# A change to a kernel

A Trainium2 kernel in Tile. Each change is traced through the code before it is run; then its result is given, and at the end why.

## The inputs

From the reference program:

~~~python
kernel_name = 'mk_adaln_attn_ffn_d2_seqx_r4_903e4a'
~~~

The reference program's inputs, by name, type and shape:

~~~text
x: float32 [8, 512, 256]
cond_1024: float32 [8, 256]
L0_cond_weight: float32 [1, 256, 256, 1]
L0_attn_adj_rows: int32 [32768]
L0_attn_adj_cols: int32 [32768]
L0_attn_adj_vals: float32 [32768]
L0_attn_wq: float32 [256, 64]
L0_attn_wk: float32 [256, 64]
L0_attn_wv_w: float32 [256, 256]
L0_attn_wv_b: float32 [256]
L0_attn_qkv_w: float32 [256, 1536]
L0_attn_out_w: float32 [512, 256]
L0_attn_out_b: float32 [256]
L0_attn_conv_w: float32 [8, 1, 33, 1]
L0_cond2_Wx: float32 [256, 1024]
L0_cond2_Wh: float32 [256, 1024]
L0_cond2_b: float32 [1024]
L0_ffn_Wq: float32 [256, 1024]
L0_ffn_bq: float32 [1024]
L0_ffn_Wk: float32 [256, 1024]
L0_ffn_bk: float32 [1024]
L0_ffn_Wv: float32 [256, 1024]
L0_ffn_bv: float32 [1024]
L0_ffn_Wr: float32 [256, 16]
L0_ffn_br: float32 [16]
L0_ffn_Wo: float32 [256, 256]
L0_ffn_bo: float32 [256]
L1_cond_base_up: float32 [256, 256]
L1_cond_base_down: float32 [256, 256]
L1_cond_ln_gamma: float32 [256]
L1_cond_ln_beta: float32 [256]
L1_cond_W1: float32 [256, 256]
L1_cond_bias1: float32 [256]
L1_cond_W2: float32 [256, 8192]
L1_cond_bias2: float32 [8192]
L1_attn_norm_weight: float32 [256]
L1_attn_w_qkv: float32 [3072, 256]
L1_attn_w_out: float32 [256, 1024]
L1_attn_persist_mem: float32 [16, 4, 64]
L1_cond2_Wx: float32 [256, 256]
L1_cond2_Wh: float32 [256, 256]
L1_cond2_b: float32 [256]
L1_ffn_gate_w: float32 [256, 16]
L1_ffn_gate_b: float32 [16]
L1_ffn_shared_wg: float32 [256, 128]
L1_ffn_shared_wu: float32 [256, 128]
L1_ffn_shared_wd: float32 [128, 256]
L1_ffn_experts_wg: float32 [16, 256, 128]
L1_ffn_experts_wu: float32 [16, 256, 128]
L1_ffn_experts_wd: float32 [16, 128, 256]
~~~

## The kernel

This version passes the check below. Parts that the changes do not touch are left out, as marked.

~~~python
from contextlib import ExitStack
from itertools import islice
import numpy as np
import concourse.bass as bass
import concourse.tile as tile
from concourse import mybir
from concourse.masks import make_causal_mask, make_identity
F32 = mybir.dt.float32
I32 = mybir.dt.int32
U32 = mybir.dt.uint32
AF = mybir.ActivationFunctionType
ALU = mybir.AluOpType
AX = mybir.AxisListType
PSUM = bass.MemoryType.PSUM
DRAM = bass.MemoryType.DRAM
P = 128
B = 8
S = 512
D = 256
E = 32768
NEG = -1.0e30
GT = 16
ORDERED = {mybir.EngineType.PE, mybir.EngineType.DVE, mybir.EngineType.Activation}
class State:
    def __init__(self, tc, inp, es):
# ... lines 26 to 28 left out
        self.ident = c.tile([P, P], F32, name="ident")
        make_identity(nc, self.ident)
# ... lines 31 to 41 left out
        with tc.tile_pool(name="c_ps", bufs=1, space=PSUM) as ps:
            pt = ps.tile([P, 2, B], F32, name="pt")
            for k in range(2):
                nc.tensor.transpose(pt[:, k, :], self.cond[:, k * P : (k + 1) * P], self.ident[:B, :B])
            nc.vector.tensor_copy(self.condT, pt)
            ph = ps.tile([P, 2, B], F32, name="ph")
            for k in range(2):
                nc.tensor.transpose(ph[:, k, :], condp[:, k * P : (k + 1) * P], self.ident[:B, :B])
            nc.vector.tensor_copy(self.h0T, ph)
    def pool(self, es, name, bufs=1, space=None):
        if space is None:
            return es.enter_context(self.tc.tile_pool(name=name, bufs=bufs))
        return es.enter_context(self.tc.tile_pool(name=name, bufs=bufs, space=space))
def bcast_rows(ap, parts, dims, offset=0):
    return bass.AP(ap.tensor, ap.offset + offset, [[0, parts]] + [list(d) for d in dims])
def load_kp(nc, pool, src, name, n, k=2, eng=None):
    t = pool.tile([P, k, n], F32, name=name)
    (eng or nc.sync).dma_start(out=t, in_=src.rearrange("(k p) n -> p k n", p=P))
# ... lines 60 to 72 left out
def nystrom(K, early, denseT, xgT):
    nc, inp = K.nc, K.inp
    ident, ones = K.ident, K.ones
    mm = nc.tensor.matmul
    H, PR, M = 8, 4, 64
    with ExitStack() as es:
# ... lines 79 to 82 left out
        ps = K.pool(es, "n_ps", 2, PSUM)
        pq = K.pool(es, "n_pq", 1, PSUM)
        pv = K.pool(es, "n_pv", 2, PSUM)
        pp = K.pool(es, "n_po", 2, PSUM)
        pt_ = K.pool(es, "n_pt", 1, PSUM)
        qkvw, outw, toep, pooled = early.qkvw, early.outw, early.toep, early.pooled
        eyes = npool.tile([P, PR, M], F32, name="eyes")
        for hh in range(2):
            r = slice(hh * 64, hh * 64 + 64)
            for pr in range(PR):
                nc.gpsimd.tensor_copy(eyes[r, pr, :], ident[r, r])
        eye = npool.tile([P, 3, PR, M], F32, name="eye")
        for n, f in enumerate((7.0, 15.0, 13.0)):
# ... lines 96 to 104 left out
        for pr in range(PR):
            for dst, base, sc in ((qlT, 0, 1.0 / 64.0), (klT, 512, 1.0 / 8.0)):
# ... lines 107 to 109 left out
                nc.scalar.activation(dst[:, pr, :], pl, AF.Copy, scale=sc)
# ... lines 111 to 114 left out
        for pr in range(PR):
            p2 = pp.tile([P, B, M], F32, name="p2", tag="po")
# ... lines 117 to 133 left out
        for i in range(2):
            nc.tensor.transpose(pm[:, i, :], mx[:, i : i + 1], ident)
# ... lines 136 to 179 left out
        for pr in range(PR):
            for dst, base, sc in ((kT, 512, 1.0), (qT, 0, 1.0 / 8.0)):
# ... lines 182 to 184 left out
                nc.scalar.activation(dst[:, pr, :], pl, AF.Copy, scale=sc)
# ... lines 186 to 192 left out
        for pr in range(PR):
# ... lines 194 to 204 left out
            for c in range(4):
                nc.tensor.transpose(pt3[:, c, :], e3[:, c * P : (c + 1) * P], ident)
# ... lines 207 to 215 left out
        for c in range(4):
            a1 = sp.tile([P, PR, 2, M], F32, name="a1")
            mx1 = sp.tile([P, 2, PR], F32, name="mx1")
            p1 = [ps.tile([P, PR, M], F32, name="p1", tag="mm") for _ in range(2)]
# ... lines 220 to 233 left out
            for pr in range(PR):
                nc.tensor.transpose(pt1[:, pr, :], a1[:, pr].rearrange("p h m -> p (h m)"), ident)
# ... lines 236 to 240 left out
        for pr in range(PR):
            po = pp.tile([P, S], F32, name="po", tag="po")
            for j in range(4):
                lo, hi = max(0, j * P - 16), min(S, j * P + 144)
                at = lo - (j * P - 16)
                for hh in range(2):
                    h = 2 * pr + hh
                    r = slice(hh * 64, hh * 64 + 64)
                    mm(po[r, lo:hi], v[:, j, h * 64 : h * 64 + 64], toep[:, h, at : at + hi - lo], start=(j == 0), stop=False, skip_group_check=True)
            for hh in range(2):
                r = slice(hh * 64, hh * 64 + 64)
                mm(po[r, :], W2[r, pr, :], a1T[r, pr, :], start=False, stop=True, skip_group_check=True)
            nc.scalar.copy(oT[:, pr, :], po)
        for dc in range(2):
            pg = ps.tile([P, S], F32, name="pg", tag="mm")
            for pr in range(PR):
                mm(pg, outw[:, pr, dc * P : (dc + 1) * P], oT[:, pr, :], start=(pr == 0), stop=(pr == PR - 1))
            nc.vector.tensor_scalar(xgT[:, dc, :], pg, K.cols[:, dc : dc + 1], None, ALU.add)
def modulated(K, pool, dr, denseT):
    nc, inp = K.nc, K.inp
    ident, xT = K.ident, K.xT
    mm = nc.tensor.matmul
    with ExitStack() as es:
# ... lines 264 to 266 left out
        ps = K.pool(es, "a_ps", 5, PSUM)
        pq = K.pool(es, "a_pq", 2, PSUM)
        et = []
        wT = load_kp(nc, tp, inp["weightT"], "wT", 256, eng=nc.scalar)
# ... lines 271 to 277 left out
        for b in range(B):
            for dc in range(2):
                pt = ps.tile([P, 2, 2, P], F32, name="pt", tag="mm")
                for k in range(2):
                    for lh in range(2):
                        at = lh * 256 + dc * P
                        nc.tensor.transpose(pt[:, k, lh, :], et[b][:, k, at : at + P], ident)
# ... lines 285 to 300 left out
        nc.vector.tensor_copy(sel, ident[0:B, 0:B].unsqueeze(2).to_broadcast([B, B, P]))
        for b in range(B):
# ... lines 303 to 307 left out
            for dc in range(2):
                pd = ps.tile([P, 2, D], F32, name="pd", tag="mm")
                for lh in range(2):
                    at = lh * 256 + dc * P
                    for k in range(2):
                        mm(pd[:, lh, :], et[b][:, k, at : at + P], wn[:, k, :], start=(k == 0), stop=(k == 1))
# ... lines 314 to 321 left out
class Edges:
    G = 8
    NE = E // P
    NG = NE // G
    def __init__(self, K, es, dr):
        nc, inp = K.nc, K.inp
        self.K = K
# ... lines 329 to 334 left out
        with K.tc.tile_pool(name="x_i", bufs=1) as ip, K.tc.tile_pool(name="x_ps", bufs=1, space=PSUM) as ps:
# ... lines 336 to 343 left out
        self.wk = load_kp(nc, xp, inp["wk"], "wk", 64, eng=nc.gpsimd)
# ... lines 345 to 347 left out
    def indices(self, ip, ps):
        K, nc, inp, NE = self.K, self.K.nc, self.K.inp, self.NE
# ... lines 350 to 361 left out
        for j in range(2):
            nc.tensor.transpose(pt[:, j, :], cf[:, j * P : (j + 1) * P], K.ident)
        nc.vector.tensor_copy(cn.rearrange("p (j e) -> p j e", j=2), pt)
        nc.gpsimd.dma_start(out=self.order.rearrange("(j c p) -> c j p", j=2, p=P), in_=cn.rearrange("p (j e) -> p j e", j=2))
    def load(self, g):
        w = self.G * P
# ... lines 368 to 370 left out
    def sums(self, enc0, es, alpha):
        K, G, NG = self.K, self.G, self.NG
        nc, mm = K.nc, K.nc.tensor.matmul
        HG = G // 2
# ... lines 375 to 378 left out
        pk = K.pool(es, "x_pk", 2, PSUM)
        pt_ = K.pool(es, "x_pt", 2, PSUM)
        pu = K.pool(es, "x_pu", 1, PSUM)
# ... lines 382 to 389 left out
        def picks(g):
            oc[g] = []
            for j in range(4):
                t = op.tile([P, G * P], F32, name="oc", tag="oc")
# ... lines 394 to 397 left out
        for g in range(NG + 2):
            if g < NG:
                self.load(g + 2)
                p = pk.tile([P, HG * P], F32, name="pk", tag="pk")
                for j, t in enumerate(oc.pop(g)):
# ... lines 403 to 407 left out
            if g > 1:
                for j in range(HG):
                    for h in range(2):
                        c = (g - 2) * G + h * HG + j
# ... lines 412 to 416 left out
            if 0 < g <= NG:
                p = pt_.tile([P, HG, P], F32, name="pt", tag="pt")
                t = ks.pop(g - 1)
                for j in range(HG):
                    nc.tensor.transpose(p[:, j, :], t[:, j * P : (j + 1) * P], K.ident)
# ... lines 422 to 435 left out
        mm(pr, K.ones, qu, start=True, stop=True)
# ... lines 437 to 442 left out
def l0_attention(K, es, states):
    nc, tc, inp = K.nc, K.tc, K.inp
    xT = K.xT
    mm = nc.tensor.matmul
# ... lines 447 to 452 left out
    def gating(gp, pp):
        TT, STT = nc.vector.tensor_tensor, nc.vector.scalar_tensor_tensor
        for t in range(0, S, GT):
# ... lines 456 to 458 left out
            pv = pp.tile([P, S], F32, name="pv", tag="pv")[:, 0 : 2 * P].rearrange("p (k n) -> p k n", k=2)
# ... lines 460 to 481 left out
    with ExitStack() as e1:
# ... lines 483 to 485 left out
        with tc.tile_pool(name="n_pre", bufs=1) as pool:
            nystrom(K, modulated(K, pool, dr, denseT), denseT, xgT)
        hT, lw = states()
        pp = K.pool(es, "a_pv", 1, PSUM)
        rest = gating(gp, pp)
        with ExitStack() as e2:
            enc0 = K.pool(e2, "a_wv").tile([P, 2, S], F32, name="enc0")
            nc.vector.tensor_tensor(enc0, denseT[:, :, 0, :], xgT, ALU.add)
            with tc.manual_schedule(engines=ORDERED):
                for g, _ in enumerate(edges.sums(enc0, e2, alpha)):
# ... lines 496 to 499 left out
    for _ in range(5):
        next(rest)
    return hT, rest, weights, pp
def lstm_weights(K, wp):
    nc, inp = K.nc, K.inp
    wx = load_kp(nc, wp, inp["lstm_wx"], "wx", 1024)
    wh = load_kp(nc, wp, inp["lstm_wh"], "wh", 1024, eng=nc.scalar)
    bias = wp.tile([P, 1024], F32, name="bias")
    nc.sync.dma_start(out=bias, in_=inp["lstm_b"].partition_broadcast(P))
    return wx, wh, bias
def lstm(K, hT, rest, weights, extra, pp):
    nc, inp = K.nc, K.inp
    ident, xT = K.ident, K.xT
    mm = nc.tensor.matmul
    TT = nc.vector.tensor_tensor
    XB = GT
    RB = 8
    with ExitStack() as es:
        wp = K.pool(es, "l_w")
        sp = K.pool(es, "l_s", 3)
        xp = K.pool(es, "l_xw", 2)
        psx = K.pool(es, "l_px", 1, PSUM)
        extra = extra(K.pool(es, "l_pa", 1, PSUM))
        psg = K.pool(es, "l_pg", 1, PSUM)
        wx, wh, bias = weights
        pick = wp.tile([P, XB, B], F32, name="pick")
        nc.vector.tensor_copy(pick, ident.rearrange("p (b t) -> p t b", b=B))
        rings = [wp.tile([P, 2, 1 + RB, B], F32, name=f"ring{i}") for i in range(2)]
        for t in rings:
            nc.vector.memset(t[:, :, 0], 0.0)
        banks = [[psg.tile([P, 2, 64], F32, name=f"pg{n}{i}") for n in ("ig", "fo")] for i in range(2)]
        gates = [(1, 0, 64), (0, 0, 0), (0, 1, 128), (1, 1, 192)]
        NC = 2 * B
        lefts = [wp.tile([P, 2 * NC], F32, name=f"left{i}") for i in range(3)]
        rights = [wp.tile([P, 2 * NC], F32, name=f"right{i}") for i in range(3)]
        cells = [wp.tile([P, 2 * NC], F32, name=f"cell{i}") for i in range(3)]
        for t in (*lefts, *cells):
            nc.vector.memset(t, 0.0)
        def half(w, n):
            return w.rearrange("p (k b two) -> p two k b", k=2, two=2)[:, n]
        def project(t0, pools=(psx,)):
            xw = xp.tile([P, 1024], F32, name="xw", tag="xw")
            xc = xp.tile([P, 2, P], F32, name="xc", tag="xc")
            for k in range(2):
                nc.gpsimd.tensor_copy(xc[:, k].rearrange("p (b t) -> p b t", b=B), xT[:, k, :, t0 : t0 + XB])
            yield xw
            for n in range(4):
                c = slice(n * 256, n * 256 + 256)
                px = pools[n % len(pools)].tile([P, S], F32, name="px", tag=("px", "pv")[n % len(pools)])[:, 0:256]
                for k in range(2):
                    mm(px, xc[:, k], wx[:, k, c], start=(k == 0), stop=(k == 1))
                    if k == 1:
                        nc.vector.tensor_tensor(xw[:, c], px, bias[:, c], ALU.add)
                    yield True
        def seed(t, j, xw):
            x = xw[:, j * 256 : j * 256 + 256].rearrange("p (a g n) -> p g a n", a=2, g=2)
            for g, dst in enumerate(banks[t // 4 % 2]):
                mm(dst[32 * j : 32 * j + 32], pick[:, t % XB : t % XB + 4].rearrange("p t b -> p (t b)"), x[:, g], start=True, stop=True)
        proj = project(0, (psx, pp))
        xw = next(proj)
        for _ in proj:
            pass
        proj = iter(())
        nxt = None
        for j in range(4):
            seed(0, j, xw)
        for _ in range(3):
            next(rest)
        E = mybir.EngineType
        K.marks = []
        es.enter_context(K.tc.manual_schedule(engines={E.PE, E.Activation, E.DVE}))
        for t in range(S):
            ring, at, now = rings[t // RB % 2], t % RB, t % 4
            for bank, a, c in gates:
                dst = banks[t // 4 % 2][bank][:, a]
                for k in range(2):
                    if t == 0:
                        hp = K.h0T[:, k, :]
                    elif at == 0:
                        hp = rings[1 - t // RB % 2][:, k, RB]
                    else:
# ... lines 581 to 593 stand in the diff
            if now < 3 and t - now + 4 < S:
                if t % XB == XB - 4:
                    xw = nxt
                for j in ((0, 1), (2,), (3,))[now]:
                    seed(t - now + 4, j, xw)
            nc.vector.tensor_tensor_scan(cell, left, right, 0.0, ALU.mult, ALU.add)
            th = sp.tile([P, 2, B], F32, name="th", tag="th")
            nc.scalar.activation(th, half(cell, 1), AF.Tanh)
            K.marks.append(TT(ring[:, :, at + 1], so, th, ALU.mult))
            at = t % XB
            busy = False
            if at in (13, 14, 15, 0, 1, 2, 3, 4):
                busy |= next(rest, None) is True
            if at in (1, 2, 7, 11):
                busy |= next(extra, None) is True
            if at == 4 and t - 4 + XB < S:
                proj = project(t - 4 + XB)
                nxt = next(proj)
            elif 4 < at < 13:
                busy |= next(proj, None) is True
            if not busy:
                mm(psx.tile([P, S], F32, name="fill", tag="px")[:, 0:256], ident, wx[:, 0, 0:256], start=True, stop=True)
            if t % RB == RB - 1:
                done = ring[:, :, 1:].rearrange("p k t b -> p k b t")
                nc.vector.tensor_reduce(K.hpart[:, t // RB % 16], done, AX.X, ALU.add)
                nc.scalar.copy(hT[:, :, :, t - RB + 1 : t + 1], done)
            if t % 64 == 5 and t > 64 or t == S - 3:
                n = t // 64
                n -= t < S - 3
                part = K.hpart[:, n % 2 * 8 : n % 2 * 8 + 7 + (n < 7)]
                nc.vector.tensor_reduce(K.hpart[:, 16 + n], part.rearrange("p n k b -> p k b n"), AX.X, ALU.add)
        for _ in extra:
            pass
# ... lines 627 to 646 left out
def routed_heads(K, hT, T):
    nc, inp = K.nc, K.inp
    ident, ones, xT = K.ident, K.ones, K.xT
    mm = nc.tensor.matmul
    NH, NA = 16, 4
    with ExitStack() as es:
# ... lines 653 to 658 left out
        pj = K.pool(es, "f_pj", 2, PSUM)
        psc = K.pool(es, "f_sc", 4, PSUM)
        ptr = K.pool(es, "f_tr", 2, PSUM)
# ... lines 662 to 697 left out
        nc.vector.tensor_tensor(gd, gi.unsqueeze(1).to_broadcast([B, B, NA]), ident[0:B, 0:B].unsqueeze(2).to_broadcast([B, B, NA]), ALU.mult)
# ... lines 699 to 712 left out
        def gather(b):
            w = gp.tile([P, 2, NA, 195], F32, name="w", tag="w")
            _, rows = nc.values_load_multi_w_load_instructions(
                wof[b : b + 1, :], engines=[mybir.EngineType.SP], min_val=0, max_val=(NH - 1) * D,
                skip_runtime_bounds_check_because="the index of a maximum of NH values, times D", bass_reorder=False,
# ... lines 718 to 740 left out
        def project(b, i):
# ... lines 742 to 744 left out
            for h in range(2):
                pp = pj.tile([P, S], F32, name="pp", tag="pj")
                for k in range(2):
                    mm(pp, wr_[:, k, i, h], hT[:, k, b, :], start=(k == 0), stop=(k == 1))
                if i == 0:
                    nc.scalar.activation(Q[b][:, i, h, :], pp, AF.Identity, bias=bs[:, h, 0:1], scale=gq[:, b : b + 1])
                else:
                    nc.scalar.activation(Q[b][:, i, h, :], pp, AF.Identity, bias=bs[:, h, 1:2])
                yield
        def values(b):
            w = W[b][0]
            v = V[b] = qp.tile([P, 4, NA, 64], F32, name="v", tag="v")
            for cc in range(2):
                pv = pj.tile([P, 2, NA, 64], F32, name="pv", tag="pj")
                for c in range(2):
                    at = (2 * cc + c) * P
                    for k in range(2):
                        mm(pv[:, c], hT[:, k, b, at : at + P], w[:, k, :, 128:192], start=(k == 0), stop=(k == 1))
                nc.vector.tensor_copy(v[:, 2 * cc : 2 * cc + 2], pv)
                yield
        def scores(b, c):
            pe = [psc.tile([P, S], F32, name="pe", tag="pe") for _ in range(NA)]
# ... lines 767 to 773 left out
            sm = SM[b, c] = [mp.tile([P, S], F32, name="sm", tag="sm") for _ in range(NA)]
# ... lines 775 to 784 left out
        def transposes(b, c):
            sm = SM.pop((b, c))
            ET[b, c] = []
            for a in range(NA):
                pt = ptr.tile([P, 4, P], F32, name="pt", tag="pt")
                for j in range(4):
                    nc.tensor.transpose(pt[:, j, :], sm[a][:, j * P : (j + 1) * P], ident)
# ... lines 792 to 817 left out
        for pieces in (project(0, 0), project(0, 1), values(0)):
            for _ in pieces:
# ... lines 820 to 822 left out
        def step(n):
# ... lines 824 to 840 left out
            for _ in range(2):
                next(turned, None)
            give(first)
            for _ in turned:
# ... lines 845 to 858 left out
        with K.tc.manual_schedule(engines=ORDERED):
            for n in range(len(units) + 1):
                step(n)
        for _ in output(B - 1):
            pass
class Layer1:
    def __init__(self, K, es, wd, start):
# ... lines 866 to 879 left out
        for n in range(12):
            c = slice(n * D, n * D + D)
            w = nc.sync.dma_start(out=self.wqkv[:, :, c], in_=inp["w_qkvT"][:, c].rearrange("(k p) n -> p k n", p=P))
            K.tc.add_manual_dep(w.ins, K.marks[S - 26 + 2 * n].ins.name, info, reason="one piece in two steps")
        self.wout = load_kp(nc, wp, inp["w_outT"], "wout", D, k=8)
    def constants(self, K, pool, bank):
# ... lines 886 to 890 left out
        for pr in range(8):
            nc.tensor.matmul(bank, pmv[:, pr, :], self.wout[:, pr, :], start=(pr == 0), stop=(pr == 7))
        nc.vector.tensor_copy(self.pmo, bank)
def adaptive_hidden(K, hT):
    nc, inp = K.nc, K.inp
    mm = nc.tensor.matmul
    with ExitStack() as es:
        wp = K.pool(es, "d_w")
        ps = K.pool(es, "d_ps", 2, PSUM)
# ... lines 900 to 920 left out
        for k in range(2):
            nc.tensor.transpose(pt[:, k, :], xm[:, k * P : (k + 1) * P], K.ident[:B, :B])
# ... lines 923 to 928 left out
def adaptive_weights(K, wd, hT, pp):
    nc, inp = K.nc, K.inp
    mm = nc.tensor.matmul
    with ExitStack() as es:
        sp = K.pool(es, "d_s", 2)
        for n in range(16):
# ... lines 935 to 939 left out
            pw = pp.tile([P, S], F32, name="pw", tag="pv")[0:B, :]
# ... lines 941 to 950 left out
class Attention:
    def __init__(self, K, T, es):
        self.K, self.T, nc = K, T, K.nc
        yp = self.yp = K.pool(es, "t_y", 1)
        self.hp = K.pool(es, "t_h", 2)
# ... lines 956 to 962 left out
        self.pmm = K.pool(es, "t_pm", 2, PSUM)
        self.ptr = K.pool(es, "t_pt", 2, PSUM)
        self.psc = K.pool(es, "t_sc", 4, PSUM)
        self.y, self.hn, self.q, self.k, self.v = {}, {}, {}, {}, {}
        self.sm, self.eT, self.oT, self.pme = {}, {}, {}, {}
    def bank(self, shape, name):
        return self.pmm.tile(shape, F32, name=name, tag="mm")
    def adapt(self, b):
        K, T, nc, mm = self.K, self.T, self.K.nc, self.K.nc.tensor.matmul
        ab = self.hp.tile([8, 4, D], F32, name="ab", tag="ab", bufs=1)
# ... lines 973 to 976 left out
        for dst, base, lhs, rhs in ((Wd, T.down, 2, 3), (Wu, T.up, 1, 0)):
            pw = self.bank([P, 2, D], "pw")
            for k in range(2):
                mm(pw[:, k, :], ab[:, lhs, k * P : (k + 1) * P], ab[:, rhs, :], start=True, stop=True)
            nc.vector.tensor_tensor(dst, pw, base, ALU.add)
# ... lines 982 to 984 left out
        for m in range(2):
            pm_ = self.bank([P, S], "pm_")
# ... lines 987 to 990 left out
    def residual(self, b):
        K, nc, mm = self.K, self.K.nc, self.K.nc.tensor.matmul
        y = self.yp.tile([P, 2, S], F32, name="y")
        for m in range(2):
            py = self.bank([P, S], "py")
            for k in range(2):
                mm(py, self.Wu[:, k, m * P : (m + 1) * P], self.mid[:, k, :], start=(k == 0), stop=(k == 1))
            nc.vector.tensor_tensor(y[:, m, :], py, K.xT[:, m, b, :], ALU.add)
            yield
        self.y = y
    def norm(self, b):
        K, nc, mm, y = self.K, self.K.nc, self.K.nc.tensor.matmul, self.y
        sq = self.yp.tile([P, 2, S], F32, name="sq", tag="mid")
        nc.scalar.activation(sq, y, AF.Square)
        yield
        pn = self.bank([P, 4], "pn")
        for c in range(4):
            for k in range(2):
                mm(pn[:, c : c + 1], sq[:, k, c * P : (c + 1) * P], K.ones[:, 0:1], start=(k == 0), stop=(k == 1))
        rstd = self.sp.tile([P, 4], F32, name="rstd", tag="rstd")
        w = self.sp.tile([P, 3, 4], F32, name="root", tag="root", bufs=1)
        v, h, bits = w[:, 0], w[:, 1], w[:, 2].bitcast(I32)
# ... lines 1013 to 1023 stand in the diff
            mm(pb[:, c, :], rstd[:, c : c + 1].to_broadcast([P, P]), K.ident, start=True, stop=True)
        hn = self.hn[b] = self.hp.tile([P, 2, S], F32, name="hn", tag="hn")
        for k in range(2):
            nc.vector.scalar_tensor_tensor(hn[:, k, :], y[:, k, :], K.cols[:, 8 + k : 9 + k], pb.rearrange("p c q -> p (c q)"), ALU.mult, ALU.mult)
        yield
    def rotated(self, b, g, i):
        K, T, nc, mm = self.K, self.T, self.K.nc, self.K.nc.tensor.matmul
        off = 4 * i
        t = self.qp.tile([P, 2, off + S], F32, name="kt" if i else "qt", tag="kt" if i else "qt")
        (self.k if i else self.q)[b, g] = t
        if i:
            nc.gpsimd.tensor_copy(t[:, :, 0:4], T.pmk[:, g])
        A, R = [], []
        for h in range(2):
            pp = self.bank([P, S], "pp")
            for k in range(2):
                mm(pp, T.wqkv[:, k, 0 : 2048].rearrange("p (i g h n) -> p i g h n", i=2, g=4, h=2)[:, i, g, h], self.hn[b][:, k, :], start=(k == 0), stop=(k == 1))
            a = self.rp.tile([P, S], F32, name="ra", tag="ra")
            r = self.rp.tile([P, S], F32, name="rr", tag="rr")
            nc.vector.tensor_tensor(a, pp, T.cos, ALU.mult)
            nc.vector.tensor_tensor(r, pp, T.sin, ALU.mult)
# ... lines 1045 to 1050 left out
    def values(self, b, g):
        T, nc, mm = self.T, self.K.nc, self.K.nc.tensor.matmul
        v = self.v[b, g] = self.vp.tile([P, 4, D], F32, name="v", tag="v")
        for cc in range(2):
            pv = self.bank([P, 2, D], "pv")
            for i in range(2):
                at = (2 * cc + i) * P
                for k in range(2):
                    mm(pv[:, i, :], self.hn[b][:, k, at : at + P], T.wqkv[:, k, 2048 + g * D : 2048 + (g + 1) * D], start=(k == 0), stop=(k == 1))
            nc.scalar.copy(v[:, 2 * cc : 2 * cc + 2, :], pv)
            yield
    def scores(self, b, g, c):
        T, nc, mm = self.T, self.K.nc, self.K.nc.tensor.matmul
# ... lines 1064 to 1066 left out
        at = slice(c * P, n)
        lo = 4 if c == 3 else 0
        pe = [self.psc.tile([P, S], F32, name="pe", tag="pe") for _ in range(4)]
        if lo:
            pp = self.bank([P, 4, 4], "ppm")
            for h in range(2):
                mm(pp.rearrange("p a m -> p (a m)"), q[:, h, at], T.pmkd[:, g, h], start=(h == 0), stop=(h == 1))
        for h in range(2):
            for a in range(4):
                r = slice(32 * a, 32 * a + 32)
                mm(pe[a][:, 0 : w - lo], q[r, h, at], k[r, h, lo:w], start=(h == 0), stop=(h == 1))
        sm = [self.mp.tile([P, 4 + S], F32, name="sm", tag="sm") for _ in range(4)]
        nm = self.sp.tile([P, 4], F32, name="nm", tag="nm")
        su = self.sp.tile([P, 4], F32, name="su", tag="su")
        if lo:
            first = self.sp.tile([P, 4], F32, name="first", tag="first")
            for a in range(4):
                nc.vector.tensor_scalar(sm[a][:, 0:4], pp[:, a, :], -1.0 / 8.0, None, ALU.mult)
            nc.vector.tensor_reduce(first, pp, AX.X, ALU.max)
# ... lines 1086 to 1104 left out
    def transposes(self, b, g, c):
        K, nc = self.K, self.K.nc
# ... lines 1107 to 1109 left out
        for i in range(4 // m):
# ... lines 1111 to 1113 left out
            for a in range(m):
                for j in range(c + 1):
                    at = a * (c + 1) + j
                    nc.tensor.transpose(pt[:, at, :], sm[i * m + a][:, 4 + j * P : 4 + (j + 1) * P], K.ident)
# ... lines 1118 to 1120 left out
    def averages(self, b, g, c):
        mm = self.K.nc.tensor.matmul
        v = self.v[b, g]
        po = self.bank([P, 2, 2, P], "po")
# ... lines 1125 to 1136 left out
    def output(self, b, dc, half):
        K, T, nc, mm = self.K, self.T, self.K.nc, self.K.nc.tensor.matmul
        if dc == half == 0:
            pt = self.bank([64, 4, P], "ptm")
            for c in range(4):
                nc.tensor.transpose(pt[:, c, :], self.pme.pop((b, c)).rearrange("p h m -> p (h m)"), K.ident)
# ... lines 1143 to 1146 left out
        px = self.bank([P, 256], "px")
# ... lines 1148 to 1153 left out
def l1_attention(K, T, start, rp):
    def all_of(pieces):
        for _ in pieces:
            pass
    with ExitStack() as es:
# ... lines 1159 to 1166 left out
        def step(n):
            now, past = (units[n] if n < len(units) else None), (units[n - 1] if n else None)
            first, rest = [], []
            if now:
                b, g, c = now
                if now == (B - 1, 1, 0):
# ... lines 1173 to 1188 left out
            soft = iter(A.scores(*now)) if now else iter(())
            turned = A.transposes(*past) if past else iter(())
            for _ in range(2):
# ... lines 1192 to 1194 left out
            for _ in turned:
# ... lines 1196 to 1205 left out
            for _ in pieces:
                pass
        with K.tc.manual_schedule(engines=ORDERED):
            for n in range(len(units) + 1):
                step(n)
        for half in range(2):
            for dc in range(2):
                if half and dc:
                    start.project(K, A.bank([P, D], "px"))
# ... lines 1215 to 1219 left out
XB = 16
BLOCKS = (9, 9, 9, 5)
class Start:
# ... lines 1223 to 1226 left out
    def load(self, K, pool):
        nc, inp = K.nc, K.inp
        self.xp = pool.tile([P, 2, P], F32, name="xp0")
        self.xw = pool.tile([P, D], F32, name="xw0")
        self.wx, self.wh = self.up, self.down
        for t, n in ((self.wx, "rnn_wx"), (self.wh, "rnn_wh")):
            nc.sync.dma_start(out=t, in_=inp[n].rearrange("(k p) n -> p k n", p=P))
        nc.sync.dma_start(out=self.xw, in_=inp["rnn_b"].partition_broadcast(P))
    def copy(self, K):
        for k in range(2):
            K.nc.gpsimd.tensor_copy(self.xp[:, k].rearrange("p (b t) -> p b t", b=B), K.xT[:, k, :, 0:XB])
    def project(self, K, px):
        for k in range(2):
            K.nc.tensor.matmul(px, self.xp[:, k], self.wx[:, k, :], start=(k == 0), stop=(k == 1))
        K.nc.vector.tensor_tensor(self.xw, px, self.xw, ALU.add)
def chunk_x(K, M, n, tag):
    xc = M.hp.tile([P, 2, P], F32, name=tag, tag=tag, bufs=4)
    for k in range(2):
        K.nc.gpsimd.tensor_copy(xc[:, k].rearrange("p (b t) -> p b t", b=B), K.xT[:, k, :, n * XB : (n + 1) * XB])
    K.nc.sync.dma_start(out=M.xres[n * P : (n + 1) * P, :], in_=xc.rearrange("p k t -> p (k t)"))
    return xc
def saved_x(K, M, n):
    if n not in M.saved and n < S // XB:
        M.saved[n] = M.hp.tile([P, 2, P], F32, name="xc", tag="xc", bufs=2)
        K.nc.sync.dma_start(out=M.saved[n].rearrange("p k t -> p (k t)"), in_=M.xres[n * P : (n + 1) * P, :])
def rnn_project(K, M):
    ahead = [chunk_x(K, M, n, "xp") for n in (1, 2)]
    for n in range(1, S // XB):
        xc = ahead.pop(0)
        if n + 2 < S // XB:
            ahead.append(chunk_x(K, M, n + 2, "xp"))
        for m in range((n - 1) * 2 * M.NT // (S // XB - 1), n * 2 * M.NT // (S // XB - 1)):
            K.nc.sync.dma_start(out=M.xs[m // M.NT][m % M.NT * P : (m % M.NT + 1) * P, :], in_=M.zero)
        px = (M.psx, M.pxt)[n % 2].tile([P, D], F32, name="px", tag=("px", "xt")[n % 2])
        for k in range(2):
            K.nc.tensor.matmul(px, xc[:, k], M.wx[:, k, :], start=(k == 0), stop=(k == 1))
            if k == 1:
                M.later(lambda n=n, px=px: K.nc.vector.tensor_tensor(M.xw[:, n - 1, :], px, M.rbias, ALU.add))
# ... lines 1265 to 1268 left out
        K.nc.sync.dma_start(out=M.wgu[:, e], in_=src[:, e, 0 : 2 * D])
        K.nc.sync.dma_start(out=M.wdn[:, e], in_=src[:, e, 2 * D : 3 * D])
        yield 0
def rnn_seed(K, M, t, j):
    pick = M.pick[:, t % XB : t % XB + 4].rearrange("p t b -> p (t b)")
    xw = M.xw[:, t // XB - 1] if t >= XB else M.xw0
    K.nc.tensor.matmul(M.pg[t // 4 % 2][32 * j : 32 * j + 32], pick, xw[:, 64 * j : 64 * j + 64], start=True, stop=True)
def rnn_step(K, M, t):
    nc, mm = K.nc, K.nc.tensor.matmul
    at, now = t % XB, t % 4
    if at == 0:
        M.last, M.ring = M.ring, M.rings[t // XB % 3]
    pg = M.pg[t // 4 % 2]
    for k in range(2):
        if t == 0:
            hp = K.h0T[:, k, :]
        elif now == 0:
            first = B + (at or XB) * 64 - 64 + 32 * k + 24
            hp = (M.ring if at else M.last)[:, first : first + B]
        else:
            first = at * 64 - 64 + 32 * k
            hp = M.ring[:, first : first + B * (now + 1)]
        for j in range(4):
            mm(pg[32 * j : 32 * j + B * (now + 1)], hp, M.wh[:, k, 64 * j : 64 * j + 64], start=False, stop=(k == 1), skip_group_check=True)
    h = M.hp.tile([P, 64], F32, name="h", tag="h")
    nc.scalar.activation(h, pg, AF.Tanh)
    M.pace = nc.vector.transpose(M.ring[:, B + 64 * at : B + 64 * at + 64], h)
class Experts:
    NE = 16
    def __init__(self, K, M, nb):
        self.K, self.M, self.nb = K, M, nb
        self.C, self.first = BLOCKS[nb], sum(BLOCKS[:nb])
# ... lines 1301 to 1307 left out
    def paced(self, dma):
        info = mybir.DependencyInfo(mybir.DependencyClass.Sync, mybir.DependencyReason.SCHED_ONLY)
        self.K.tc.add_manual_dep(dma.ins, self.M.pace.ins.name, info, reason="one at a time")
    def chunk(self, c, ring):
        K, M, NE = self.K, self.M, self.NE
        nc, mm, later = K.nc, K.nc.tensor.matmul, M.later
        t0 = (self.first + c) * XB
        hT = M.hp.tile([P, 2, B, XB], F32, name="hT", tag="hT")
# ... lines 1316 to 1320 left out
        for n in range(2):
            saved_x(K, M, t0 // XB + n)
        xc = M.saved[t0 // XB]
# ... lines 1324 to 1328 left out
        mm(ph[:, 0 : P + NE], hk[0], M.wr[:, 0], start=True, stop=False, skip_group_check=True)
        mm(ph[:, P : D + NE], hk[1], M.wr[:, 1], start=False, stop=True, skip_group_check=True)
# ... lines 1331 to 1339 left out
        pw = M.pgu.tile([P, 2, P], F32, name="pw", tag="gu")
# ... lines 1341 to 1359 left out
        mm(pd, a, M.wd, start=True, stop=False)
        yield 1
        pj = pd.rearrange("p (j k r) -> p k j r", j=4, k=2)
        for k in range(2):
            mm(pj[:, k], xc[:, k], K.ident, start=False, stop=(k == 1))
# ... lines 1365 to 1375 left out
    def rank(self):
        K, M, NE, NT, C, rp, top = self.K, self.M, self.NE, self.NT, self.C, self.rp, self.top
        nc, mm = K.nc, K.nc.tensor.matmul
# ... lines 1379 to 1386 left out
        both = rp("both", [C, NE])
# ... lines 1388 to 1392 left out
        src, dst = run, half
        for d in (1, 2, 4, 8)[: 3 + (C > 8)]:
            nc.vector.tensor_copy(dst[:, 0:d, :], src[:, 0:d, :])
            nc.vector.tensor_tensor(dst[:, d:, :], src[:, d:, :], src[:, 0 : C + 1 - d, :], ALU.add)
            src, dst = dst, src
# ... lines 1398 to 1440 left out
        group = f"scatter{self.nb}"
        for c in range(C):
            for i in range(2):
# ... lines 1444 to 1450 left out
                K.tc.declare_no_dep(w.ins, group=group, reason="rows of their own")
                K.tc.add_to_no_dep_group(group, w.ins)
                for _ in range(1 + i):
                    yield 0
    def tiles(self):
        K, M, NT = self.K, self.M, self.NT
        nc, mm, later = K.nc, K.nc.tensor.matmul, M.later
        W, X, A, T = {}, {}, {}, {}
        def whose(m):
            n = min(4, NT - m)
            _, v = nc.values_load_multi_w_load_instructions(
                self.wrow[0:1, m : m + n], engines=[mybir.EngineType.Pool], min_val=0, max_val=self.NE - 1,
                skip_runtime_bounds_check_because="the expert is a count, limited to NE - 1 by a minimum", bass_reorder=False,
# ... lines 1464 to 1475 left out
        def turn(m, k):
            if k == 0:
                T[m] = M.pxt.tile([P, 2, P], F32, name="pt", tag="xt")
            nc.tensor.transpose(T[m][:, k, :], X[m][:, k * P : (k + 1) * P], K.ident)
# ... lines 1480 to 1483 left out
        def gate(m, g):
            pg = M.pgu.tile([P, P], F32, name="pg", tag="gu")
            for k in range(2):
                mm(pg, W[m][:, k * D + g * P : k * D + (g + 1) * P], X[m][:, k, :], start=(k == 0), stop=(k == 1))
# ... lines 1488 to 1492 left out
            def part():
                if g == 0:
                    nc.scalar.activation(a, pg, AF.Sigmoid)
                nc.vector.tensor_tensor(a, pg, a, ALU.mult)
            later(part)
        def down(m):
            py = M.pd.tile([P, D], F32, name="py", tag="pd")
# ... lines 1500 to 1509 left out
        for _ in range(5):
# ... lines 1511 to 1529 left out
    def collect(self):
        K, M, nc = self.K, self.M, self.K.nc
        C, Y = self.C, {}
        for c in range(C + 2):
            for i in range(2):
                if c < C:
# ... lines 1536 to 1541 left out
                    for _ in range(2 if M.left else 0):
# ... lines 1543 to 1548 left out
            if c > 1:
                t0 = (self.first + c - 2) * XB
                nc.sync.dma_start(out=M.out[:, t0 : t0 + XB, :], in_=acc)
def rnn_moe(K, out, start):
    nc, inp, mm = K.nc, K.inp, K.nc.tensor.matmul
    with ExitStack() as es:
        wp = K.pool(es, "m_w")
        M = Scope()
        M.NT = 2 * max(BLOCKS) + 15
        dr = K.pool(es, "m_dram", 1, DRAM)
        M.xs = [dr.tile([M.NT * P, D], F32, name=f"xs{i}") for i in range(2)]
        M.ys = [dr.tile([M.NT * P, D], F32, name=f"ys{i}") for i in range(2)]
        M.wgu = K.xT.rearrange("p k b t -> p (k b t)").rearrange("p (e n) -> p e n", e=16)
        M.xres = dr.tile([S // XB * P, D], F32, name="xres")
        M.saved = {}
        M.wdn = wp.tile([P, 16, D], F32, name="wdn")
        M.zero = wp.tile([P, D], F32, name="zero")
        nc.vector.memset(M.zero, 0.0)
        M.experts = inp["experts"]
        M.wx, M.wh, M.xw0 = start.wx, start.wh, start.xw
        M.rbias = wp.tile([P, D], F32, name="rbias")
        nc.sync.dma_start(out=M.rbias, in_=inp["rnn_b"].partition_broadcast(P))
        nc.sync.dma_start(out=M.xres[0:P, :], in_=start.xp.rearrange("p k t -> p (k t)"))
        M.wr = wp.tile([P, 2, P + 16], F32, name="wr")
        for k in range(2):
            nc.sync.dma_start(out=M.wr[:, k, P - k * P : P - k * P + 16], in_=inp["gate_w"][k * P : (k + 1) * P, :])
            nc.gpsimd.tensor_copy(M.wr[:, k, k * 16 : k * 16 + P], K.ident)
        M.rb = wp.tile([P, 16], F32, name="rb")
        nc.sync.dma_start(out=M.rb, in_=inp["gate_b"].partition_broadcast(P))
        M.wg = load_kp(nc, wp, inp["shared_wg"], "wg", P)
        M.wu = load_kp(nc, wp, inp["shared_wu"], "wu", P)
        M.wd = wp.tile([P, D], F32, name="wd")
        nc.sync.dma_start(out=M.wd, in_=inp["shared_wd"])
        M.iota = wp.tile([P, 16], F32, name="iota")
        M.tile = wp.tile([P, M.NT], F32, name="tile")
        M.pcol = wp.tile([P, 1], F32, name="pcol")
# ... lines 1585 to 1587 left out
        M.before = wp.tile([P, P], F32, name="before")
        nc.vector.tensor_scalar(M.before, col, M.pcol, None, ALU.is_gt)
        M.out = out
        M.xw = wp.tile([P, S // XB - 1, D], F32, name="xw")
        M.rp = K.pool(es, "m_r", 2)
        M.sp = K.pool(es, "m_s", 4)
        M.wp = K.pool(es, "m_e", 4)
        M.ap = K.pool(es, "m_a", 2)
        M.rings = [wp.tile([P, B + XB * 64], F32, name=f"ring{i}") for i in range(3)]
        for t in M.rings:
            nc.gpsimd.memset(t[:, 0:B], 0.0)
        M.pick = wp.tile([P, XB, B], F32, name="pick")
        nc.vector.tensor_copy(M.pick, K.ident.rearrange("p (b t) -> p t b", b=B))
        M.hp = K.pool(es, "m_h", 2)
        M.psx = K.pool(es, "m_px", 1, PSUM)
        psg = K.pool(es, "m_pg", 1, PSUM)
        M.pg = [psg.tile([P, 64], F32, name=f"pg{i}") for i in range(2)]
        M.pxt = K.pool(es, "m_xt", 1, PSUM)
        M.pgu = K.pool(es, "m_gu", 2, PSUM)
        M.pd = K.pool(es, "m_pd", 2, PSUM)
        M.ring = None
        due = []
        M.later = due.append
        for j in range(4):
            rnn_seed(K, M, 0, j)
        E = mybir.EngineType
        def consume():
            now = due[:]
            due.clear()
            for f in now:
# ... lines 1618 to 1626 left out
        def ranked(x):
            yield from x.rank()
            for _ in range(6):
                yield 0
            big.append(tiled(x))
        def tiled(x):
            yield from x.tiles()
            gathers.append(x.collect())
        def chunk(x, c, ring):
            yield from x.chunk(c, ring)
            if c == x.C - 1:
                ranks.append(ranked(x))
        M.left = True
        nb, at = -1, 0
        with K.tc.manual_schedule(engines={E.PE, E.Activation, E.DVE}):
            for t in range(S):
                if t % XB == 0:
                    if t == XB * sum(BLOCKS[: nb + 1]):
                        nb += 1
                        block, at = Experts(K, M, nb), 0
                rnn_step(K, M, t)
                consume()
                advance(ranks)
# ... lines 1650 to 1658 stand in the diff
            while chunks or ranks or big or gathers:
                consume()
                M.left = bool(chunks or ranks or big)
                advance(ranks)
                advance(gathers)
                if advance(chunks) or advance(big):
                    M.pace = M.last
            consume()
NAMES = [
    "x", "cond", "cond_p", "cols", "weightT", "qkv_w", "out_w", "wq", "wk", "wv_w", "conv", "rows", "cols_i", "vals",
    "lstm_wx", "lstm_wh", "lstm_b", "moh_w", "moh_wr", "moh_br", "moh_wo",
    "ada_w1", "ada_w2", "ada_b2", "ln_gamma", "ln_beta", "base_down", "base_upT",
    "w_qkvT", "w_outT", "cos", "sin", "pm_k", "pm_kd", "pm_v",
    "rnn_wx", "rnn_wh", "rnn_b", "gate_w", "gate_b", "shared_wg", "shared_wu", "shared_wd", "experts",
]
def two_layers_kernel(tc, *args):
    inp, out = dict(zip(NAMES, args)), args[-1]
    with ExitStack() as es:
        K = State(tc, inp, es)
        with tc.tile_pool(name="wd", bufs=1, space=DRAM) as dp, ExitStack() as eh:
# ... lines 1679 to 1681 left out
            def states():
                hp = eh.enter_context(tc.tile_pool(name="hT", bufs=1, side="right"))
                lw = el.enter_context(tc.tile_pool(name="l_w", bufs=1, side="right"))
                K.hpart = hp.tile([P, 24, 2, B], F32, name="hpart")
                K.moh_wr = load_kp(K.nc, hp, inp["moh_wr"], "wr", 16)
                K.moh_br = hp.tile([B, 16], F32, name="br")
                K.nc.sync.dma_start(out=K.moh_br, in_=inp["moh_br"].partition_broadcast(B))
                return hp.tile([P, 2, B, S], F32, name="hT"), lw
            with ExitStack() as e0:
                adaptive_hidden(K, gT)
                hT, rest, weights, pp = l0_attention(K, e0, states)
                lstm(K, hT, rest, weights, lambda ps: adaptive_weights(K, wd, gT, ps), pp)
# ... lines 1694 to 1707 left out
def lay_out(i):
# ... lines 1709 to 1719 left out
    def gates(w):
# ... lines 1721 to 1740 left out
    return dict(
# ... lines 1742 to 1763 left out
        lstm_wx=gates(i["L0_cond2_Wx"][F]),
        lstm_wh=gates(i["L0_cond2_Wh"][F]),
        lstm_b=gates(i["L0_cond2_b"]),
# ... lines 1767 to 1813 left out
~~~

## The check

Each version is built for the chip and then run in the instruction-level simulator with its race detector on. The run must end, and the outputs must be finite and agree with the reference within bounds. A version can fail by a data race, a semaphore race, a deadlock, NaN or inf, wrong values, a read of memory that it has not written, or a refusal by the build. The simulator fills memory that was never written with NaN and refuses most reads of bytes that still belong to an earlier tile. Tile gives a tile its slot at its first write; tiles of one tag take their slots in the order in which the code first writes them, while other ready work may be reordered; a deadlock over slots is found when the kernel is built.

## Change 1, to the kernel above

~~~diff
--- before.py
+++ after.py
@@ -581,13 +581,16 @@
                         hp = ring[:, k, at - now : at + 1].rearrange("p t b -> p (t b)")
                     for j in range(4):
                         w = wh[:, k, j * 256 + c : j * 256 + c + 64]
-                        mm(dst[32 * j : 32 * j + B * (now + 1)], hp, w, start=False, stop=(k == 1), skip_group_check=True)
+                        w = mm(dst[32 * j : 32 * j + B * (now + 1)], hp, w, start=False, stop=(k == 1), skip_group_check=True)
+                        K.tc.add_to_no_dep_group(f"sum{bank}{a}{t}", w.ins)
             left, right, cell, was = lefts[t % 3], rights[t % 3], cells[t % 3], cells[(t - 1) % 3]
             sf = sp.tile([P, 2, B], F32, name="sf", tag="sf")
             so = sp.tile([P, 2, B], F32, name="so", tag="so", bufs=2)
             for n, (to, f) in enumerate(((sf, AF.Sigmoid), (half(right, 0), AF.Sigmoid), (half(left, 1), AF.Tanh), (so, AF.Sigmoid))):
                 G = sp.tile([P, 2, 32], F32, name="G", tag=f"G{n}")
-                nc.vector.transpose(G.rearrange("p k b -> p (k b)"), banks[t // 4 % 2][gates[n][0]][:, gates[n][1]])
+                bank, a, _ = gates[n]
+                w = nc.vector.transpose(G.rearrange("p k b -> p (k b)"), banks[t // 4 % 2][bank][:, a])
+                K.tc.declare_no_dep(w.ins, group=f"sum{bank}{1 - a}{t}", reason="other columns of the bank")
                 nc.scalar.activation(to, G[:, :, B * now : B * now + B], f)
                 if n == 2:
                     TT(half(right, 1), sf, half(was, 1), ALU.mult)
@@ -1013,11 +1016,12 @@
         nc.vector.tensor_scalar(v, pn, 1.0 / D, float(np.finfo(np.float32).eps), ALU.mult, ALU.add)
         nc.vector.tensor_scalar(bits, v.bitcast(I32), 1, None, ALU.logical_shift_right)
         nc.vector.tensor_scalar(rstd.bitcast(I32), bits, -1.0, 1597463007.0, ALU.mult, ALU.add)
+        eng = nc.gpsimd if b else nc.vector
         for _ in range(4):
-            nc.gpsimd.tensor_tensor(h, rstd, rstd, ALU.mult)
-            nc.gpsimd.tensor_tensor(h, h, v, ALU.mult)
-            nc.gpsimd.tensor_scalar(h, h, -0.5, 1.5, ALU.mult, ALU.add)
-            nc.gpsimd.tensor_tensor(rstd, rstd, h, ALU.mult)
+            eng.tensor_tensor(h, rstd, rstd, ALU.mult)
+            eng.tensor_tensor(h, h, v, ALU.mult)
+            eng.tensor_scalar(h, h, -0.5, 1.5, ALU.mult, ALU.add)
+            eng.tensor_tensor(rstd, rstd, h, ALU.mult)
         yield
         pb = self.bank([P, 4, P], "pb")
         for c in range(4):
@@ -1650,9 +1654,10 @@
                 advance(gathers)
                 idle = not (advance(chunks) or advance(big))
                 if idle:
-                    mm(M.pgu.tile([P, D], F32, name="fill", tag="gu"), K.ident, M.wx[:, 0, :], start=True, stop=True)
-                if t + 4 < S:
-                    rnn_seed(K, M, t // 4 * 4 + 4, t % 4)
+                    mm(M.pgu.tile([P, P], F32, name="fill", tag="gu"), K.ident, M.wx[:, 0, 0:P], start=True, stop=True)
+                for j in ((0, 1), (2,), (3,), ())[t % 4]:
+                    if t // 4 * 4 + 4 < S:
+                        rnn_seed(K, M, t // 4 * 4 + 4, j)
                 if t % XB == XB - 1:
                     chunks.append(chunk(block, at, M.ring))
                     at += 1
~~~

### Trace

1. The diff by hunk.
- Hunk 1, `lstm`: each recurrent `mm` into `banks[t // 4 % 2][bank][:, a]` joins the group `sum{bank}{a}{t}`. Each `nc.vector.transpose` of gate `(bank, a)` declares no dependency on group `sum{bank}{1 - a}{t}`. Touches the four PSUM tiles `pgig0`, `pgfo0`, `pgig1`, `pgfo1` of pool `l_pg`, and rebinds the names `w`, `bank`, `a`.
- Hunk 2, `Attention.norm`: the Newton loop on `h`, `rstd`, `v` runs on VectorE for `b == 0` and on GpSimd otherwise.
- Hunk 3, `rnn_moe`: the `fill` tile of tag `gu` shrinks from `[P, D]` to `[P, P]`; the four `rnn_seed` calls into `M.pg` are redistributed as `((0, 1), (2,), (3,), ())[t % 4]`.

2. Layout of the gate tiles. `psg.tile([P, 2, 64], F32, ...)` is 2 × 64 × 4 = 512 bytes per partition, padded to one 2 KiB bank. Index `a = 0` is bytes 0 to 255, `a = 1` is bytes 256 to 511. Both halves of a tile lie in one bank. The writes `dst[32 * j : 32 * j + B * (now + 1)]` with j = 0..3 touch all four quadrants. The transpose reads `banks[...][bank][:, a]`, all 128 partitions, so all four quadrants too.

3. Order on TensorE in one step. `gates = [(1, 0, 64), (0, 0, 0), (0, 1, 128), (1, 1, 192)]`, eight matmuls each (k = 0..1, j = 0..3). At t = 0 the set is `banks[0]`:
- matmuls 1 to 8: `pgfo0`, a = 0, group `sum100`
- 9 to 16: `pgig0`, a = 0, group `sum000`
- 17 to 24: `pgig0`, a = 1, group `sum010`
- 25 to 32: `pgfo0`, a = 1, group `sum110`

The Trainium skill, "PSUM — Partial Sum Buffer", states that matmuls start and complete in program order, so a wait on matmul m covers all before m and none after.

4. Do the group names collide? `bank` and `a` are one digit each and `t` follows, so `sum0112` can only be bank 0, a 1, t 12. Each name is unique. The calls `add_to_no_dep_group(group, w.ins)` and `declare_no_dep(w.ins, group=..., reason=...)` have the form used in `Experts.rank`. The rebinding `w = mm(...)` happens after the arguments are evaluated, and `w = wh[...]` is set again at the next j. `bank` and `a` are reassigned by `for bank, a, c in gates` each step. No value changes through the names.

5. What each transpose waits for, t = 0.
- n = 0: reads `pgfo0[:, 0]`, depends on matmuls 1 to 8, and is declared free of `sum110`, matmuls 25 to 32, which write the same tile.
- n = 1: reads `pgig0[:, 0]`, depends on 9 to 16, free of `sum010`, matmuls 17 to 24.
- n = 2: reads `pgig0[:, 1]`, depends on 17 to 24, free of `sum000` (9 to 16). Completion of 24 implies completion of 16 by step 3, so this one is ordered.
- n = 3: reads `pgfo0[:, 1]`, depends on 25 to 32, which cover 1 to 8. Ordered as well.

Before the change, the bank-level tracking tied n = 0 to matmul 32 and n = 1 to matmul 24; these two edges are what the declaration removes.

6. Does another path order transpose n = 1 against matmuls 17 to 24? In the direction transpose after matmul: the earlier VectorE instruction, transpose n = 0, waited only for matmul 8, and its output `G` of tag `G1` is last read by an activation of an earlier step. Nothing on VectorE has waited for matmul 24 at that point. In the direction matmul after transpose: matmuls 17 to 24 read `hp` and `wh`. At t = 0 `hp = K.h0T[:, k, :]`; at t = 1 it is `ring[:, k, 0:2]`, written by `TT(ring[:, :, at + 1], so, th, ALU.mult)` of step 0; at t = 8 it is `rings[0][:, k, 8]`. All come from the previous step, the same operand that matmul 1 needs. `tc.manual_schedule` fixes the order within each engine's queue and adds no wait between engines. TensorE therefore runs from 16 straight into 17 while VectorE is released to read the bank.

7. Is this a conflict, given the reason "other columns of the bank"? The byte claim is true: bytes 0 to 255 against 256 to 511. The same PSUM page of the Trainium skill states that any two different engines on one bank × quadrant collide, whether they touch the same bytes or disjoint columns, that the hardware does not arbitrate, and that PSUM is to be guarded by bank × quadrant and not by address. By step 2 bank and quadrants coincide. So the VectorE read of `pgig0[:, 0]` and the TensorE writes of `pgig0[:, 1]` are an unordered pair on one bank.

8. The pair for n = 0. The transpose of `pgfo0[:, 0]` is released after matmul 8, and matmuls 25 to 32 come sixteen matmuls later. Time may separate them, but no semaphore does: matmul 25 waits for nothing that VectorE produces in this step. It is a second unordered pair.

9. Middle and last trips. At t = 6, `t // 4 % 2 = 1`, now = 2: writes cover partitions 32j to 32j + 23 of `pgig1` and `pgfo1`, groups `sum016` and `sum116` are dropped for n = 1 and n = 0. At t = 511, set 127 % 2 = 1, now = 3, writes cover all 32 partitions of each quadrant. The same two pairs appear in each of the 512 steps. The `seed` matmuls go to the other set (`t - now + 4`) and join no group, so their edges stay.

10. Hunk 2. `h = w[:, 1]`, `v = w[:, 0]` and `rstd` are fp32 SBUF, `[P, 4]`, all starting at partition 0; `tensor_tensor` and `tensor_scalar` are legal on VectorE with these. `rstd` and `v` are written by the `tensor_scalar` lines above, `h` by the first line of the loop. The dependent chain on one engine needs semaphores, which Tile places since no declaration touches these tiles. The arithmetic is unchanged.

11. Hunk 3, fill. Output `[128, 128]`, stationary `K.ident` `[128, 128]`, moving `M.wx[:, 0, 0:P]` `[128, 128]`: shapes agree. The tile still takes one bank of tag `gu`, at the same place in the write order, and nothing reads it.

12. Hunk 3, seeds. t = 0 seeds j = 0, 1 of group 4 into `M.pg[1]`, t = 1 seeds j = 2, t = 2 seeds j = 3, t = 3 none; all four are written before step 4 accumulates. Each seed has `start=True` on its own quadrant `32 * j`, so no other quadrant's bits are cleared. Last trips: t = 504..506 seed group 508; for t = 508, 512 < 512 is false. The old test `t + 4 < S` held for t up to 507, the same groups. For `M.xw`: group 16 is first seeded at t = 12 in both versions, reading `M.xw[:, 0]`, so the earliest read of each chunk does not move. The seeded tile was last read by the Tanh of step t − 1 or earlier, an edge Tile keeps.

13. Weighing. Hunks 2 and 3 keep values and the ordering that the data needs. Hunk 1 removes the only edges between a VectorE read and TensorE writes on the same bank and quadrants, from t = 0 of `lstm` on, on every schedule. Removing edges creates no cycle and no new allocation, so deadlock and refusal are not expected. How the detector treats a declared pair is not printed, which leaves some room for a pass. The forecast is a PSUM bank conflict, first between transpose n = 0 or n = 1 and the later matmuls into `pgfo0` or `pgig0`.

Verdict before the run: it fails with a data race (chance of passing: 12 in 100).

### Result

The version failed with a data race.

~~~text
PsumBankConflict: PSUM bank conflict (core 0): DVE READ(pgfo0_3260) and the earlier PE WRITE(pgfo0_3260) both use PSUM bank 4, partitions 0-31, and nothing orders them: the earlier instruction is PE instruction #1417 and engine DVE is only synchronized with PE instructions through #1400.
Prior Instruction I-3346 :  PE Matmult out=[dt.float32@pgfo0_3260_set+64:[[128, 8], [1, 64]]] in=[dt.float32@wh_1580_set+192:[[2048, 128], [1, 64]], dt.float32@h0T_72_set:[[16, 128], [1, 8]]] start_tensor_calc=False stop_tensor_calc=False tile_size=(128, 32) tile_position=(0, 0) 
Current Instruction I-3357 : DVE StreamTranspose wait:S[PE_49]>=1400 out=[dt.float32@G_3356_set:[[64, 128], [1, 64]]] in=[dt.float32@pgfo0_3260_set:[[128, 128], [1, 64]]]  update:S[DVE_49]++1
  Fil
~~~

## Trying a fix

Step 8 found it: #1400 is matmul 8; #1417, seventeen later, is matmul 25, writing `pgfo0` at +64. The `declare_no_dep` line removed their edge. Early reads need f and i in one bank, g and o in the other, with every edge kept.

~~~diff
--- before.py
+++ after.py
@@ -528,6 +528,6 @@
         for t in rings:
             nc.vector.memset(t[:, :, 0], 0.0)
-        banks = [[psg.tile([P, 2, 64], F32, name=f"pg{n}{i}") for n in ("ig", "fo")] for i in range(2)]
-        gates = [(1, 0, 64), (0, 0, 0), (0, 1, 128), (1, 1, 192)]
+        banks = [[psg.tile([P, 2, 64], F32, name=f"pg{n}{i}") for n in ("if", "go")] for i in range(2)]
+        gates = [(0, 1, 64), (0, 0, 0), (1, 0, 128), (1, 1, 192)]
         NC = 2 * B
         lefts = [wp.tile([P, 2 * NC], F32, name=f"left{i}") for i in range(3)]
@@ -553,5 +553,5 @@
                     yield True
         def seed(t, j, xw):
-            x = xw[:, j * 256 : j * 256 + 256].rearrange("p (a g n) -> p g a n", a=2, g=2)
+            x = xw[:, j * 256 : j * 256 + 256].rearrange("p (g a n) -> p g a n", a=2, g=2)
             for g, dst in enumerate(banks[t // 4 % 2]):
                 mm(dst[32 * j : 32 * j + 32], pick[:, t % XB : t % XB + 4].rearrange("p t b -> p (t b)"), x[:, g], start=True, stop=True)
@@ -582,6 +582,5 @@
                     for j in range(4):
                         w = wh[:, k, j * 256 + c : j * 256 + c + 64]
-                        w = mm(dst[32 * j : 32 * j + B * (now + 1)], hp, w, start=False, stop=(k == 1), skip_group_check=True)
-                        K.tc.add_to_no_dep_group(f"sum{bank}{a}{t}", w.ins)
+                        mm(dst[32 * j : 32 * j + B * (now + 1)], hp, w, start=False, stop=(k == 1), skip_group_check=True)
             left, right, cell, was = lefts[t % 3], rights[t % 3], cells[t % 3], cells[(t - 1) % 3]
             sf = sp.tile([P, 2, B], F32, name="sf", tag="sf")
@@ -590,6 +589,5 @@
                 G = sp.tile([P, 2, 32], F32, name="G", tag=f"G{n}")
                 bank, a, _ = gates[n]
-                w = nc.vector.transpose(G.rearrange("p k b -> p (k b)"), banks[t // 4 % 2][bank][:, a])
-                K.tc.declare_no_dep(w.ins, group=f"sum{bank}{1 - a}{t}", reason="other columns of the bank")
+                nc.vector.transpose(G.rearrange("p k b -> p (k b)"), banks[t // 4 % 2][bank][:, a])
                 nc.scalar.activation(to, G[:, :, B * now : B * now + B], f)
                 if n == 2:
~~~

The first two transposes now wait for matmul 16, while matmuls 17 to 32 write the other bank; the last two wait for matmul 32. Each same-bank pair keeps its edge. The bank count stays four. The new risk is a mismatch between `seed` and `gates`: columns 0 and 64 go to bank 0, 128 and 192 to bank 1, in both. A fault hidden in the later hunks remains possible, though steps 10 to 12 argue against one. Chance of passing: 90 in 100.

The patched version passed the check.

The run confirms that the patched version passes the check (not run on a chip). The patch cures the fault and gives up part of the overlap: f waits for matmul 16, not 8, and g for matmul 32, not 24. "Early reads need f and i in one bank" is too strong, since separate banks would also serve, though, with both sets kept for every gate, not beside the pools printed here: three banks for each of the two sets, plus one each for `l_px`, `l_pa` and `a_pv`, make nine, and PSUM has eight. Hunks 2 and 3 passed together with it.

## Why change 1 failed

The rule comes from the Trainium skill, "PSUM — Partial Sum Buffer": two engines that access one bank × quadrant at the same time collide, even on disjoint columns. Before the change, Tile's bank tracking made each transpose wait for all earlier writes to its tile.

On a chip, wherever the two accesses overlap in time, the skill page gives `PSUM_COLLISION` and mostly wrong reads (not run).

The trace in hindsight. The forecast was right. Step 7 supplied the rule and step 8 named the reported pair. The `pgig0` pair of steps 6 and 7 is not reported: the printed message names one pair only, and the patched version no longer has that pair in one bank.

Step 6 is false in "All come from the previous step": at t = 0 `K.h0T` is written in `State`, and at t = 1 index 0 of `ring[:, k, 0:2]` comes from the `memset`. Step 6 is also loose on `G`: tag `G1` is the output of transpose n = 1, not n = 0, and at t = 0 no earlier step has read it. The conclusion stands.

Two points rested on unprinted behaviour: that `manual_schedule` adds no cross-engine wait (step 6) and how the detector treats a declared pair (step 13). The message settles both for this pair: the wait stops at matmul 8 and the declaration does not excuse it.

To carry over. Where a change drops a dependency between two engines' accesses to PSUM, compare bank and quadrant, not columns. For a read beside TensorE writes, find the last matmul that the reader, or an instruction ahead of it in its queue, still waits for. Any later matmul into that bank × quadrant is unordered unless the reader, or an instruction ahead of it in its queue, waits for something ordered after that matmul, or that matmul, or an instruction ahead of it in the queue, waits for the read or for something ordered after the read.
